# A change to a kernel

A Trainium2 kernel in Tile. Each change is traced through the code before it is run; then its result is given, and at the end why.

## The inputs

From the reference program:

~~~python
kernel_name = 'mk_rec_standalone_d1_rec_eca47e'
def setup_inputs(seed: int = 0):
    np.random.seed(seed)
    _w = jnp.asarray
    def _rec_inputs():
        import jax
        import jax.numpy as jnp
        _rk = jax.random.key(seed)
        r_x = -0.000520686 + 1.00062 * jax.random.normal(jax.random.fold_in(_rk, 1), (4096, 32, 16), jnp.float32)
        return r_x
    r_x = _rec_inputs()
    def _L0_rec_setup():
        import jax, jax.numpy as jnp
        import numpy as np
        EPS = 1e-05
        ROWS, FIELDS, EMB = (4096, 32, 16)
        def _batchnorm(h, gamma, beta):
            mean = jnp.mean(h, axis=(0, 2), keepdims=True)
            var = jnp.var(h, axis=(0, 2), keepdims=True)
            return (h - mean) * jax.lax.rsqrt(var + EPS) * gamma[None, :, None] + beta[None, :, None]
        def _cin_layer(out, x, W, b, gamma, beta):
            r, _, e = x.shape
            h = jnp.einsum('rne,rfe->rnfe', out, x).reshape(r, -1, e)
            h = jnp.einsum('rce,oc->roe', h, W) + b[None, :, None]
            return _batchnorm(h, gamma, beta)
        key = jax.random.key(seed)
        k = jax.random.split(key, 5)
        x = jax.random.normal(k[0], (ROWS, FIELDS, EMB), dtype=jnp.float32)
        W1 = jax.random.normal(k[1], (128, 1024), dtype=jnp.float32) * (1.0 / np.sqrt(1024))
        b1 = jax.random.normal(k[2], (128,), dtype=jnp.float32) * 0.01
        W2 = jax.random.normal(k[3], (128, 2048), dtype=jnp.float32) * (1.0 / np.sqrt(2048))
        b2 = jax.random.normal(k[4], (128,), dtype=jnp.float32) * 0.01
        g1 = jnp.ones((128,), jnp.float32)
        beta1 = jnp.zeros((128,), jnp.float32)
        g2 = jnp.ones((128,), jnp.float32)
        beta2 = jnp.zeros((128,), jnp.float32)
        return {'x': x, 'W1': W1, 'b1': b1, 'g1': g1, 'beta1': beta1, 'W2': W2, 'b2': b2, 'g2': g2, 'beta2': beta2}
    _L0_rec_all = _L0_rec_setup()
    _L0_rec_in = {k: v for k, v in _L0_rec_all.items() if k in ('W1', 'b1', 'g1', 'beta1', 'W2', 'b2', 'g2', 'beta2', )}
    del _L0_rec_all
    return {
        "r_x": r_x,
        "L0_rec_W1": _L0_rec_in["W1"],
        "L0_rec_b1": _L0_rec_in["b1"],
        "L0_rec_g1": _L0_rec_in["g1"],
        "L0_rec_beta1": _L0_rec_in["beta1"],
        "L0_rec_W2": _L0_rec_in["W2"],
        "L0_rec_b2": _L0_rec_in["b2"],
        "L0_rec_g2": _L0_rec_in["g2"],
        "L0_rec_beta2": _L0_rec_in["beta2"],
    }
~~~

## The kernel

This version passes the check below.

~~~python
from contextlib import ExitStack
import concourse.bass as bass
import concourse.tile as tile
from concourse import mybir
from concourse._compat import with_exitstack
FP = mybir.dt.float32
AF = mybir.ActivationFunctionType
ALU = mybir.AluOpType
AX = mybir.AxisListType
P = 128
ROWS, FIELDS, EMB = 4096, 32, 16
SITES = ROWS * EMB
T = 1024
NT = SITES // T
BLK = 512
NB = SITES // BLK
KEEP = 64
EPS = 1e-5
OFF_A, OFF_B, OFF_D = (1, 1), (0, 5), (18, -3)
XROWS = 50
SB = 8
def fields(off):
    return [
        (off[0] + (2 * gh + gl) * off[1] + i) % FIELDS
        for gh in range(2) for i in range(FIELDS) for gl in range(2)
    ]
def pairs():
    a, b, d = (fields(o) for o in (OFF_A, OFF_B, OFF_D))
    c = b[64:] + b[:64]
    return [list(zip(*xy)) for xy in ((a, b), (a, d), (c, d), (b, d))]
SQUARES = next(m for m, c in enumerate(pairs()) if any(n == f for n, f in c))
def segments(widths, t):
    c = 0
    for w in widths.get(t, [T]):
        yield c, w
        c += w
@with_exitstack
def tile_cin(ctx: ExitStack, tc: tile.TileContext, x, w1, w2, wl, bn, sel, out):
    nc = tc.nc
    const = ctx.enter_context(tc.tile_pool(name="const", bufs=1))
    dram = ctx.enter_context(tc.tile_pool(name="dram", bufs=1, space=bass.MemoryType.DRAM))
    psum = ctx.enter_context(tc.tile_pool(name="psum", bufs=3, space=bass.MemoryType.PSUM))
    psmall = ctx.enter_context(tc.tile_pool(name="psmall", bufs=1, space=bass.MemoryType.PSUM))
    w1_sb = const.tile([P, 4, P], FP, tag="w1", name="w1_sb")
    w1m_sb = const.tile([P, 4, P], FP, tag="w1m", name="w1m_sb")
    nc.scalar.dma_start(w1_sb, w1[0])
    nc.scalar.dma_start(w1m_sb, w1[1])
    bn_sb = const.tile([P, 6], FP, tag="bn", name="bn_sb")
    nc.scalar.dma_start(bn_sb, bn)
    b1, g1, beta1, b2, g2, beta2 = (bn_sb[:, k : k + 1] for k in range(6))
    wl_sb = const.tile([P, SB, P], FP, tag="wl", name="wl_sb")
    wlm_sb = const.tile([P, P], FP, tag="wlm", name="wlm_sb")
    wlh_sb = const.tile([P, P], FP, tag="wlh", name="wlh_sb")
    selm = const.tile([P, SB + 1], FP, tag="selm", name="selm")
    nc.scalar.dma_start(wlh_sb, bass.AP(wl.tensor, wl.offset, [[P, 16], [0, SB], [1, P]]))
    nc.scalar.dma_start(wlm_sb, bass.AP(wl.tensor, wl.offset + 16 * P, [[P, 16], [0, SB], [1, P]]))
    nc.scalar.dma_start(selm, sel[:, 4 * P :])
    w2_sb = const.tile([P, 16, P], FP, tag="w2", name="w2_sb")
    sel_sb = const.tile([KEEP, 4, P], FP, tag="sel", name="sel_sb")
    for m in range(4):
        if m == SQUARES:
            nc.vector.scalar_tensor_tensor(
                w1_sb[:, m, :], w1m_sb[:, m, :], selm[:, SB : SB + 1], w1_sb[:, m, :], ALU.mult, ALU.add
            )
        else:
            nc.vector.tensor_tensor(w1_sb[:, m, :], w1_sb[:, m, :], w1m_sb[:, m, :], ALU.add)
    nc.vector.tensor_tensor(wlh_sb, wlh_sb, wlm_sb, ALU.add)
    for g in range(SB):
        nc.vector.tensor_scalar(wl_sb[:, g, :], wlh_sb, selm[:, g : g + 1], None, ALU.mult)
    d1 = const.tile([P, ROWS], FP, tag="d1", name="d1")
    stats1 = const.tile([P, NB + 4, 6], FP, tag="stats1", name="stats1")
    def sums(ps, w, d, lo, row, stats, n):
        for k in range(0, w, BLK):
            e = min(k + BLK, w)
            nc.vector.bn_stats(stats[:, n, :], ps[:, k:e])
            n += 1
        nc.vector.tensor_reduce(
            d[lo:, row : row + w // EMB],
            ps[lo:, :w].rearrange("p (r e) -> p r e", e=EMB),
            AX.X,
            ALU.add,
        )
        return n
    def batchnorm(stats, n, bias, gamma, beta, l):
        mv = const.tile([P, 2], FP, tag=f"mv{l}", name=f"mv{l}")
        nc.vector.bn_aggr(mv, stats[:, :n, :].rearrange("p a b -> p (a b)"))
        ve = const.tile([P, 1], FP, tag=f"ve{l}", name=f"ve{l}")
        nc.vector.tensor_scalar(ve, mv[:, 1:2], EPS, None, ALU.add)
        sd = const.tile([P, 1], FP, tag=f"sd{l}", name=f"sd{l}")
        nc.scalar.activation(sd, ve, AF.Sqrt)
        mean = const.tile([P, 1], FP, tag=f"mean{l}", name=f"mean{l}")
        nc.vector.tensor_tensor(mean, mv[:, 0:1], bias, ALU.add)
        r = const.tile([P, 1], FP, tag=f"r{l}", name=f"r{l}")
        nc.vector.reciprocal(r, sd)
        c = const.tile([P, 1], FP, tag=f"c{l}", name=f"c{l}")
        nc.vector.tensor_scalar(c, r, r, ve, ALU.mult, ALU.mult)
        nc.vector.tensor_scalar(c, c, -0.5, 1.5, ALU.mult, ALU.add)
        ss = const.tile([P, 3], FP, tag=f"ss{l}", name=f"ss{l}")
        nc.vector.tensor_scalar(ss[:, 0:1], r, c, gamma, ALU.mult, ALU.mult)
        ms = const.tile([P, 1], FP, tag=f"ms{l}", name=f"ms{l}")
        nc.vector.tensor_tensor(ms, mean, ss[:, 0:1], ALU.mult)
        nc.vector.tensor_tensor(ss[:, 1:2], beta, ms, ALU.subtract)
        bs = const.tile([P, 1], FP, tag=f"bs{l}", name=f"bs{l}")
        nc.vector.scalar_tensor_tensor(bs, bias, ss[:, 0:1], ss[:, 1:2], ALU.mult, ALU.add)
        nc.vector.tensor_scalar(ss[:, 2:3], bs, float(EMB), None, ALU.mult)
        return ss
    WIDTHS1 = {0: [256, 256, 512], NT - 1: [512, 256, 256]}
    h = [dram.tile([KEEP, T], FP, tag=f"h{t}", name=f"h{t}") for t in range(NT)]
    n1 = 0
    with ExitStack() as l1:
        apool = l1.enter_context(tc.tile_pool(name="apool", bufs=3))
        xpool = l1.enter_context(tc.tile_pool(name="xpool", bufs=3))
        lpool = l1.enter_context(tc.tile_pool(name="lpool", bufs=2))
        zlpool = l1.enter_context(tc.tile_pool(name="zlpool", bufs=2))
        zpool = l1.enter_context(tc.tile_pool(name="zpool", bufs=4))
        kpool = l1.enter_context(tc.tile_pool(name="kpool", bufs=3))
        zls = {}
        def leftover(t, c0, w):
            l = lpool.tile([P, 2, T], FP, tag="l", name="l")
            for k in range(2):
                nc.sync.dma_start(
                    l[:, k, :w],
                    bass.AP(
                        x.tensor, x.offset + (t * XROWS + 16 * k) * T + c0, [[T, 16], [XROWS * T, SB], [1, w]]
                    ),
                )
            z = zls[t][1]
            nc.vector.tensor_tensor(z[:, c0 : c0 + w], l[:, 0, :w], l[:, 1, :w], ALU.mult)
        for t in range(NT):
            if t % SB == 0:
                zls = {t: (t, zlpool.tile([P, T], FP, tag="zl", name="zl"))}
            zl = zls[t - t % SB][1]
            for c0, w in segments(WIDTHS1, t):
                a = apool.tile([P, T], FP, tag="a", name="a")
                cbd = xpool.tile([P, 3, T], FP, tag="x", name="cbd")
                for dst, off in ((a[:, :w], OFF_A), (cbd[:, 1, :w], OFF_B), (cbd[:, 2, :w], OFF_D)):
                    for gh in range(2):
                        nc.sync.dma_start(
                            dst[KEEP * gh : KEEP * (gh + 1)],
                            bass.AP(
                                x.tensor,
                                x.offset + (t * XROWS + off[0] + 2 * gh * off[1]) * T + c0,
                                [[T, FIELDS], [off[1] * T, 2], [1, w]],
                            ),
                        )
                if t == 0:
                    leftover(t, c0, w)
                elif t % SB == 0:
                    leftover(t, 0, T)
                nc.scalar.copy(cbd[:KEEP, 0, :w], cbd[KEEP:, 1, :w])
                nc.scalar.copy(cbd[KEEP:, 0, :w], cbd[:KEEP, 1, :w])
                zs = []
                for one, two in ((a[:, :w], cbd[:, 1:3, :w]), (cbd[:, 2, :w], cbd[:, 0:2, :w])):
                    z = zpool.tile([P, 2, T], FP, tag="z", name="z")
                    nc.vector.tensor_tensor(
                        z[:, :, :w], one.unsqueeze(1).to_broadcast([P, 2, w]), two, ALU.mult
                    )
                    zs += [z[:, 0, :w], z[:, 1, :w]]
                ps = psum.tile([P, T], FP, tag="ps", name="ps")
                for k in range(0, w, BLK):
                    e = min(k + BLK, w)
                    for m in range(4):
                        nc.tensor.matmul(ps[:, k:e], w1_sb[:, m, :], zs[m][:, k:e], start=(m == 0), stop=False)
                    nc.tensor.matmul(
                        ps[:, k:e], wl_sb[:, t % SB, :], zl[:, c0 + k : c0 + e], start=False, stop=True
                    )
                kt = kpool.tile([KEEP, T], FP, tag="k", name="kt")
                nc.scalar.activation(kt[:, :w], ps[:KEEP, :w], AF.Identity, bias=b1[:KEEP])
                nc.scalar.dma_start(h[t][:, c0 : c0 + w], kt[:, :w])
                n1 = sums(ps, w, d1, KEEP, (t * T + c0) // EMB, stats1, n1)
            if t == 0:
                nc.scalar.dma_start(w2_sb, w2)
                nc.scalar.dma_start(sel_sb, sel[:KEEP, : 4 * P])
    ss1 = batchnorm(stats1, n1, b1, g1, beta1, 1)
    ps_ss = psmall.tile([P, 4, 2], FP, tag="ss", name="ps_ss")
    for i in range(4):
        nc.tensor.matmul(ps_ss[:, i, :], sel_sb[:, i, :], ss1[:KEEP, 0:2], start=True, stop=True)
    ssa = const.tile([P, 4, 2], FP, tag="ssa", name="ssa")
    nc.vector.tensor_copy(ssa, ps_ss)
    d2 = const.tile([P, ROWS], FP, tag="d2", name="d2")
    stats2 = const.tile([P, NB + 4, 6], FP, tag="stats2", name="stats2")
    n2 = 0
    WIDTHS2 = {0: [256, 256, 512], NT - 1: [512, 256, 256]}
    with ExitStack() as l2:
        bpool = l2.enter_context(tc.tile_pool(name="bpool", bufs=2))
        npool = l2.enter_context(tc.tile_pool(name="npool", bufs=10))
        zpool = l2.enter_context(tc.tile_pool(name="zpool2", bufs=4))
        for t in range(NT):
            for c0, w in segments(WIDTHS2, t):
                b = bpool.tile([P, 4, T], FP, tag="b", name="b")
                nc.sync.dma_start(
                    b[:, :, :w],
                    bass.AP(x.tensor, x.offset + t * XROWS * T + c0, [[0, 16], [T, FIELDS], [1, w]]),
                )
                ps = psum.tile([P, T], FP, tag="ps", name="ps")
                for i in range(4):
                    src = h[t][16 * i : 16 * (i + 1), c0 : c0 + w]
                    a = npool.tile([P, T], FP, tag="a", name="a")
                    nc.sync.dma_start(a[:, :w], src.unsqueeze(1).to_broadcast([16, 8, w]))
                    nc.scalar.activation(
                        a[:, :w], a[:, :w], AF.Identity, scale=ssa[:, i, 0:1], bias=ssa[:, i, 1:2]
                    )
                    for g in range(2):
                        z = zpool.tile([P, 2, T], FP, tag="z", name="z")
                        nc.vector.tensor_tensor(
                            z[:, :, :w],
                            a[:, :w].unsqueeze(1).to_broadcast([P, 2, w]),
                            b[:, 2 * g : 2 * g + 2, :w],
                            ALU.mult,
                        )
                        for j in range(2):
                            m = 4 * i + 2 * g + j
                            for k in range(0, w, BLK):
                                e = min(k + BLK, w)
                                nc.tensor.matmul(
                                    ps[:, k:e], w2_sb[:, m, :], z[:, j, k:e], start=(m == 0), stop=(m == 15)
                                )
                n2 = sums(ps, w, d2, 0, (t * T + c0) // EMB, stats2, n2)
            if t == 1:
                nc.gpsimd.tensor_scalar(
                    d1[KEEP:], d1[KEEP:], ss1[KEEP:, 0:1], ss1[KEEP:, 2:3], ALU.mult, ALU.add
                )
                nc.scalar.dma_start(out[:KEEP], d1[KEEP:])
    ss2 = batchnorm(stats2, n2, b2, g2, beta2, 2)
    Q = ROWS // 4
    for q in range(4):
        o = d2[:, q * Q : (q + 1) * Q]
        nc.vector.tensor_scalar(o, o, ss2[:, 0:1], ss2[:, 2:3], ALU.mult, ALU.add)
        (nc.sync if q % 2 == 0 else nc.scalar).dma_start(out[KEEP:, q * Q : (q + 1) * Q], o)
def kernel(**inputs):
    import numpy as np
    import concourse.bacc as bacc
    from concourse.bass_utils import run_bass_kernel_spmd
    x = np.asarray(inputs["r_x"])
    w1 = np.asarray(inputs["L0_rec_W1"])
    w2 = np.asarray(inputs["L0_rec_W2"])
    xt = x.reshape(NT, T // EMB, FIELDS, EMB).transpose(0, 2, 1, 3).reshape(NT, FIELDS, T)
    xt = np.concatenate([xt, xt[:, : XROWS - FIELDS]], axis=1)
    w1nf = w1.reshape(P, FIELDS, FIELDS).transpose(1, 2, 0)
    idx = np.array(pairs()).transpose(2, 1, 0)
    w1t = np.stack([w1nf[idx[0], idx[1]], w1nf[idx[1], idx[0]]])
    i = np.arange(16)
    wlt = np.stack([w1nf[i, i + 16], w1nf[i + 16, i]])
    w2t = np.ascontiguousarray(w2.reshape(P, 4, 16, 8, 4).transpose(2, 3, 1, 4, 0)).reshape(P, 16, P)
    bn = np.stack(
        [np.asarray(inputs[f"L0_rec_{k}"]) for k in ("b1", "g1", "beta1", "b2", "g2", "beta2")], axis=1
    )
    sel = np.zeros((P, 4 * P + SB + 1), np.float32)
    for i in range(4):
        for p in range(P):
            sel[16 * i + p // 8, i * P + p] = 1.0
    sel[np.arange(P), 4 * P + np.arange(P) % SB] = 1.0
    sel[:, 4 * P + SB] = [n != f for n, f in pairs()[SQUARES]]
    nc = bacc.Bacc("TRN2", target_bir_lowering=False, num_devices=1)
    arrays, args = {}, []
    for name, a in (("x", xt), ("w1", w1t), ("w2", w2t), ("wl", wlt), ("bn", bn), ("sel", sel)):
        a = np.ascontiguousarray(a)
        arrays[f"in_{name}"] = a
        args.append(
            nc.dram_tensor(f"in_{name}", a.shape, mybir.dt.from_np(a.dtype), kind="ExternalInput").ap()
        )
    out = nc.dram_tensor("out", (KEEP + P, ROWS), FP, kind="ExternalOutput").ap()
    with tile.TileContext(nc) as tc:
        tile_cin(tc, *args, out)
    r = run_bass_kernel_spmd(nc, [arrays], core_ids=[0])
    return np.ascontiguousarray(r.results[0]["out"].T)
~~~

## The check

Each version is built for the chip and then run in the instruction-level simulator with its race detector on. The run must end, and the outputs must be finite and agree with the reference within bounds. A version can fail by a data race, a semaphore race, a deadlock, NaN or inf, wrong values, a read of memory that it has not written, or a refusal by the build. The simulator fills memory that was never written with NaN and refuses most reads of bytes that still belong to an earlier tile. Tile gives a tile its slot at its first write; tiles of one tag take their slots in the order in which the code first writes them, while other ready work may be reordered; a deadlock over slots is found when the kernel is built.

## Change 1, to the kernel above

~~~diff
--- before.py
+++ after.py
@@ -4,6 +4,7 @@
 from concourse import mybir
 from concourse._compat import with_exitstack
 FP = mybir.dt.float32
+BF = mybir.dt.bfloat16
 AF = mybir.ActivationFunctionType
 ALU = mybir.AluOpType
 AX = mybir.AxisListType
@@ -13,12 +14,14 @@
 T = 1024
 NT = SITES // T
 BLK = 512
-NB = SITES // BLK
 KEEP = 64
 EPS = 1e-5
 OFF_A, OFF_B, OFF_D = (1, 1), (0, 5), (18, -3)
 XROWS = 50
 SB = 8
+PARTS = [(0, 3), (48, 3), (96, 2)]
+FIRST1, LAST1 = [512, 512], [512, 512]
+FIRST2, LAST2 = [256, 256, 512], [512, 256, 256]
 def fields(off):
     return [
         (off[0] + (2 * gh + gl) * off[1] + i) % FIELDS
@@ -29,204 +32,325 @@
     c = b[64:] + b[:64]
     return [list(zip(*xy)) for xy in ((a, b), (a, d), (c, d), (b, d))]
 SQUARES = next(m for m, c in enumerate(pairs()) if any(n == f for n, f in c))
-def segments(widths, t):
-    c = 0
-    for w in widths.get(t, [T]):
-        yield c, w
-        c += w
+def segments(first, last):
+    found = []
+    for t in range(NT):
+        c = 0
+        for w in first if t == 0 else last if t == NT - 1 else [T]:
+            found.append((t, c, w))
+            c += w
+    return found
+def blocks(w):
+    return [slice(k, min(k + BLK, w)) for k in range(0, w, BLK)]
 @with_exitstack
 def tile_cin(ctx: ExitStack, tc: tile.TileContext, x, w1, w2, wl, bn, sel, out):
     nc = tc.nc
     const = ctx.enter_context(tc.tile_pool(name="const", bufs=1))
     dram = ctx.enter_context(tc.tile_pool(name="dram", bufs=1, space=bass.MemoryType.DRAM))
-    psum = ctx.enter_context(tc.tile_pool(name="psum", bufs=3, space=bass.MemoryType.PSUM))
-    psmall = ctx.enter_context(tc.tile_pool(name="psmall", bufs=1, space=bass.MemoryType.PSUM))
-    w1_sb = const.tile([P, 4, P], FP, tag="w1", name="w1_sb")
-    w1m_sb = const.tile([P, 4, P], FP, tag="w1m", name="w1m_sb")
-    nc.scalar.dma_start(w1_sb, w1[0])
-    nc.scalar.dma_start(w1m_sb, w1[1])
-    bn_sb = const.tile([P, 6], FP, tag="bn", name="bn_sb")
-    nc.scalar.dma_start(bn_sb, bn)
-    b1, g1, beta1, b2, g2, beta2 = (bn_sb[:, k : k + 1] for k in range(6))
-    wl_sb = const.tile([P, SB, P], FP, tag="wl", name="wl_sb")
-    wlm_sb = const.tile([P, P], FP, tag="wlm", name="wlm_sb")
-    wlh_sb = const.tile([P, P], FP, tag="wlh", name="wlh_sb")
-    selm = const.tile([P, SB + 1], FP, tag="selm", name="selm")
-    nc.scalar.dma_start(wlh_sb, bass.AP(wl.tensor, wl.offset, [[P, 16], [0, SB], [1, P]]))
-    nc.scalar.dma_start(wlm_sb, bass.AP(wl.tensor, wl.offset + 16 * P, [[P, 16], [0, SB], [1, P]]))
-    nc.scalar.dma_start(selm, sel[:, 4 * P :])
-    w2_sb = const.tile([P, 16, P], FP, tag="w2", name="w2_sb")
-    sel_sb = const.tile([KEEP, 4, P], FP, tag="sel", name="sel_sb")
-    for m in range(4):
+    psum = ctx.enter_context(tc.tile_pool(name="psum", bufs=4, space=bass.MemoryType.PSUM))
+    xpool = ctx.enter_context(tc.tile_pool(name="xpool", bufs=4))
+    rpool = ctx.enter_context(tc.tile_pool(name="rpool", bufs=9))
+    ppool = ctx.enter_context(tc.tile_pool(name="ppool", bufs=2))
+    qpool = ctx.enter_context(tc.tile_pool(name="qpool", bufs=4))
+    zpool = ctx.enter_context(tc.tile_pool(name="zpool", bufs=6))
+    ctx.enter_context(tc.manual_schedule())
+    def ctile(name, shape, dtype=FP):
+        return const.tile(shape, dtype, tag=name, name=name)
+    def xat(t, row, col, dims):
+        return bass.AP(x.tensor, x.offset + (t * XROWS + row) * T + col, dims)
+    w1_sb = ctile("w1", [P, 4, P])
+    w1m_sb = ctile("w1m", [P, 4, P])
+    small = ctile("small", [P, 10 + SB])
+    w2_sb = ctile("w2", [P, 16, P])
+    sel_sb = ctile("sel", [KEEP, P + 8])
+    wl1_sb = ctile("wl1", [P, P], BF)
+    wl2_sb = ctile("wl2", [P, SB, P], BF)
+    d1 = const.tile([P, ROWS // 2], FP, tag="d", name="d1")
+    columns = [small[:, k : k + 1] for k in range(10 + SB)]
+    (b1, g1, beta1, b2, g2, beta2, unequal), part, mine = columns[:7], columns[7:10], columns[10:]
+    def pair_weights(m):
         if m == SQUARES:
             nc.vector.scalar_tensor_tensor(
-                w1_sb[:, m, :], w1m_sb[:, m, :], selm[:, SB : SB + 1], w1_sb[:, m, :], ALU.mult, ALU.add
+                w1_sb[:, m, :], w1m_sb[:, m, :], unequal, w1_sb[:, m, :], ALU.mult, ALU.add
             )
         else:
             nc.vector.tensor_tensor(w1_sb[:, m, :], w1_sb[:, m, :], w1m_sb[:, m, :], ALU.add)
-    nc.vector.tensor_tensor(wlh_sb, wlh_sb, wlm_sb, ALU.add)
-    for g in range(SB):
-        nc.vector.tensor_scalar(wl_sb[:, g, :], wlh_sb, selm[:, g : g + 1], None, ALU.mult)
-    d1 = const.tile([P, ROWS], FP, tag="d1", name="d1")
-    stats1 = const.tile([P, NB + 4, 6], FP, tag="stats1", name="stats1")
-    def sums(ps, w, d, lo, row, stats, n):
-        for k in range(0, w, BLK):
-            e = min(k + BLK, w)
-            nc.vector.bn_stats(stats[:, n, :], ps[:, k:e])
-            n += 1
+    def split(value, first, second, third, rest):
+        nc.scalar.copy(first, value)
+        nc.vector.tensor_tensor(rest, value, first, ALU.subtract)
+        yield
+        nc.scalar.copy(second, rest)
+        nc.vector.tensor_tensor(third, rest, second, ALU.subtract)
+        yield
+    def leftover_weights():
+        wl_sb = rpool.tile([P, T], FP, tag="r", name="wl")[:, : 4 * P].rearrange("p (a b c) -> p a b c", a=2, b=2)
+        nc.gpsimd.dma_start(wl_sb, wl)
+        yield
+        w = rpool.tile([P, T], FP, tag="r", name="wlw")[:, : 2 * P].rearrange("p (a c) -> p a c", a=2)
+        rest = rpool.tile([P, T], FP, tag="r", name="wlr")[:, : 2 * P].rearrange("p (a c) -> p a c", a=2)
+        p = qpool.tile([P, T], BF, tag="q", name="wlp")[:, : 6 * P].rearrange("p (k a c) -> p k a c", k=3, a=2)
+        nc.vector.tensor_tensor(w, wl_sb[:, :, 0, :], wl_sb[:, :, 1, :], ALU.add)
+        yield from split(w, p[:, 0], p[:, 1], p[:, 2], rest)
+        nc.vector.tensor_scalar(wl1_sb, p[:, 0, 0], part[0], None, ALU.mult)
+        for k in (1, 2):
+            nc.vector.scalar_tensor_tensor(wl1_sb, p[:, k, 0], part[k], wl1_sb, ALU.mult, ALU.add)
+        for g in range(SB):
+            nc.vector.tensor_scalar(wl2_sb[:, g, :], p[:, 2, 1], mine[g], None, ALU.mult)
+        yield
+    count = {}
+    def statistics(ps, w, stats):
+        for b in blocks(w):
+            n = count.get(id(stats), 0)
+            nc.vector.bn_stats(stats[:, n, :], ps[:, b])
+            count[id(stats)] = n + 1
+    def sums(d, row, h):
+        w = h.shape[1]
         nc.vector.tensor_reduce(
-            d[lo:, row : row + w // EMB],
-            ps[lo:, :w].rearrange("p (r e) -> p r e", e=EMB),
-            AX.X,
-            ALU.add,
-        )
-        return n
-    def batchnorm(stats, n, bias, gamma, beta, l):
-        mv = const.tile([P, 2], FP, tag=f"mv{l}", name=f"mv{l}")
-        nc.vector.bn_aggr(mv, stats[:, :n, :].rearrange("p a b -> p (a b)"))
-        ve = const.tile([P, 1], FP, tag=f"ve{l}", name=f"ve{l}")
+            d[:, row : row + w // EMB], h.rearrange("p (r e) -> p r e", e=EMB), AX.X, ALU.add
+        )
+    def batchnorm(stats, bias, gamma, beta, l, between):
+        mv, ve, sd, r, rg, c, mean = (
+            ctile(f"{n}{l}", [P, 2 if n == "mv" else 1]) for n in ("mv", "ve", "sd", "r", "rg", "c", "mean")
+        )
+        ss = ctile(f"ss{l}", [P, 3])
+        nc.vector.bn_aggr(mv, stats.rearrange("p a b -> p (a b)"))
         nc.vector.tensor_scalar(ve, mv[:, 1:2], EPS, None, ALU.add)
-        sd = const.tile([P, 1], FP, tag=f"sd{l}", name=f"sd{l}")
         nc.scalar.activation(sd, ve, AF.Sqrt)
-        mean = const.tile([P, 1], FP, tag=f"mean{l}", name=f"mean{l}")
-        nc.vector.tensor_tensor(mean, mv[:, 0:1], bias, ALU.add)
-        r = const.tile([P, 1], FP, tag=f"r{l}", name=f"r{l}")
+        nc.vector.tensor_scalar(mean, mv[:, 0:1], bias, -1.0, ALU.add, ALU.mult)
+        between()
         nc.vector.reciprocal(r, sd)
-        c = const.tile([P, 1], FP, tag=f"c{l}", name=f"c{l}")
         nc.vector.tensor_scalar(c, r, r, ve, ALU.mult, ALU.mult)
+        nc.vector.tensor_scalar(rg, r, gamma, None, ALU.mult)
         nc.vector.tensor_scalar(c, c, -0.5, 1.5, ALU.mult, ALU.add)
-        ss = const.tile([P, 3], FP, tag=f"ss{l}", name=f"ss{l}")
-        nc.vector.tensor_scalar(ss[:, 0:1], r, c, gamma, ALU.mult, ALU.mult)
-        ms = const.tile([P, 1], FP, tag=f"ms{l}", name=f"ms{l}")
-        nc.vector.tensor_tensor(ms, mean, ss[:, 0:1], ALU.mult)
-        nc.vector.tensor_tensor(ss[:, 1:2], beta, ms, ALU.subtract)
-        bs = const.tile([P, 1], FP, tag=f"bs{l}", name=f"bs{l}")
-        nc.vector.scalar_tensor_tensor(bs, bias, ss[:, 0:1], ss[:, 1:2], ALU.mult, ALU.add)
-        nc.vector.tensor_scalar(ss[:, 2:3], bs, float(EMB), None, ALU.mult)
+        nc.vector.tensor_tensor(ss[:, 0:1], rg, c, ALU.mult)
+        nc.vector.scalar_tensor_tensor(ss[:, 1:2], mean, ss[:, 0:1], beta, ALU.mult, ALU.add)
         return ss
-    WIDTHS1 = {0: [256, 256, 512], NT - 1: [512, 256, 256]}
     h = [dram.tile([KEEP, T], FP, tag=f"h{t}", name=f"h{t}") for t in range(NT)]
-    n1 = 0
-    with ExitStack() as l1:
-        apool = l1.enter_context(tc.tile_pool(name="apool", bufs=3))
-        xpool = l1.enter_context(tc.tile_pool(name="xpool", bufs=3))
-        lpool = l1.enter_context(tc.tile_pool(name="lpool", bufs=2))
-        zlpool = l1.enter_context(tc.tile_pool(name="zlpool", bufs=2))
-        zpool = l1.enter_context(tc.tile_pool(name="zpool", bufs=4))
-        kpool = l1.enter_context(tc.tile_pool(name="kpool", bufs=3))
-        zls = {}
-        def leftover(t, c0, w):
-            l = lpool.tile([P, 2, T], FP, tag="l", name="l")
-            for k in range(2):
+    segs = segments(FIRST1, LAST1)
+    N = len(segs)
+    stats1 = const.tile([P, sum(len(blocks(w)) for *_, w in segs), 6], FP, tag="stats", name="stats1")
+    xs, zs, pss, ls, ps3, qs, ds = {}, {}, {}, {}, {}, {}, {}
+    def load1(s):
+        t, c0, w = segs[s]
+        xt = xs[s] = xpool.tile([P, 4, T], FP, tag="x", name="xt")
+        for k, off in ((0, OFF_A), (2, OFF_B), (3, OFF_D)):
+            for gh in range(2):
                 nc.sync.dma_start(
-                    l[:, k, :w],
-                    bass.AP(
-                        x.tensor, x.offset + (t * XROWS + 16 * k) * T + c0, [[T, 16], [XROWS * T, SB], [1, w]]
-                    ),
+                    xt[KEEP * gh : KEEP * (gh + 1), k, :w],
+                    xat(t, off[0] + 2 * gh * off[1], c0, [[T, FIELDS], [off[1] * T, 2], [1, w]]),
                 )
-            z = zls[t][1]
-            nc.vector.tensor_tensor(z[:, c0 : c0 + w], l[:, 0, :w], l[:, 1, :w], ALU.mult)
-        for t in range(NT):
-            if t % SB == 0:
-                zls = {t: (t, zlpool.tile([P, T], FP, tag="zl", name="zl"))}
-            zl = zls[t - t % SB][1]
-            for c0, w in segments(WIDTHS1, t):
-                a = apool.tile([P, T], FP, tag="a", name="a")
-                cbd = xpool.tile([P, 3, T], FP, tag="x", name="cbd")
-                for dst, off in ((a[:, :w], OFF_A), (cbd[:, 1, :w], OFF_B), (cbd[:, 2, :w], OFF_D)):
-                    for gh in range(2):
-                        nc.sync.dma_start(
-                            dst[KEEP * gh : KEEP * (gh + 1)],
-                            bass.AP(
-                                x.tensor,
-                                x.offset + (t * XROWS + off[0] + 2 * gh * off[1]) * T + c0,
-                                [[T, FIELDS], [off[1] * T, 2], [1, w]],
-                            ),
-                        )
-                if t == 0:
-                    leftover(t, c0, w)
-                elif t % SB == 0:
-                    leftover(t, 0, T)
-                nc.scalar.copy(cbd[:KEEP, 0, :w], cbd[KEEP:, 1, :w])
-                nc.scalar.copy(cbd[KEEP:, 0, :w], cbd[:KEEP, 1, :w])
-                zs = []
-                for one, two in ((a[:, :w], cbd[:, 1:3, :w]), (cbd[:, 2, :w], cbd[:, 0:2, :w])):
-                    z = zpool.tile([P, 2, T], FP, tag="z", name="z")
-                    nc.vector.tensor_tensor(
-                        z[:, :, :w], one.unsqueeze(1).to_broadcast([P, 2, w]), two, ALU.mult
+    def load_leftover(t, c0, w):
+        ls[t, c0] = [rpool.tile([P, T], FP, tag="r", name="l") for _ in range(2)]
+        for k, l in enumerate(ls[t, c0]):
+            nc.sync.dma_start(l[:, :w], xat(t, 16 * k, c0, [[XROWS * T, SB], [T, 16], [1, w]]))
+    def leftover(t, c0, w):
+        if t not in ps3:
+            ps3[t] = ppool.tile([P, 3, T], BF, tag="p3", name="p3")
+        p3 = ps3[t][:, :, c0 : c0 + w]
+        l, m = (one[:, :w] for one in ls.pop((t, c0)))
+        nc.vector.tensor_tensor(l, l, m, ALU.mult)
+        yield from split(l, p3[:, 0], p3[:, 1], p3[:, 2], m)
+    def spread(s):
+        t, c0, w = segs[s]
+        q = qs[s] = qpool.tile([P, T], BF, tag="q", name="q")
+        g = 16 * (t % SB)
+        for k, (row, copies) in enumerate(PARTS):
+            src = ps3[t - t % SB][g : g + 16, k, c0 : c0 + w]
+            nc.sync.dma_start(
+                q[row : row + 16 * copies, :w], src.unsqueeze(1).to_broadcast([16, copies, w])
+            )
+    def turn(s):
+        xt, w = xs[s], segs[s][2]
+        nc.scalar.copy(xt[:KEEP, 1, :w], xt[KEEP:, 2, :w])
+        nc.scalar.copy(xt[KEEP:, 1, :w], xt[:KEEP, 2, :w])
+    def products1(s):
+        xt, w = xs.pop(s), segs[s][2]
+        zs[s] = []
+        for u, (one, two) in enumerate(((0, slice(2, 4)), (3, slice(1, 3)))):
+            z = zpool.tile([P, 2, T], FP, tag="z", name="z")
+            if s == 0:
+                for k in range(2):
+                    pair_weights(2 * u + k)
+                    nc.vector.tensor_tensor(z[:, k, :w], xt[:, one, :w], xt[:, two, :w][:, k, :], ALU.mult)
+            else:
+                nc.vector.tensor_tensor(
+                    z[:, :, :w], xt[:, one, :w].unsqueeze(1).to_broadcast([P, 2, w]), xt[:, two, :w], ALU.mult
+                )
+            zs[s] += [z[:, 0, :], z[:, 1, :]]
+    def matmul1(s):
+        ps = pss[s] = psum.tile([P, T], FP, tag="ps", name="ps")
+        for b in blocks(segs[s][2]):
+            for m, z in enumerate(zs[s]):
+                nc.tensor.matmul(ps[:, b], w1_sb[:, m, :], z[:, b], start=(m == 0), stop=False)
+        del zs[s]
+    def matmul1_leftover(s):
+        t, c0, w = segs[s]
+        ps, q, p3 = pss[s], qs.pop(s), ps3[t - t % SB][:, 2, c0 : c0 + w]
+        for b in blocks(w):
+            nc.tensor.matmul(ps[:, b], wl1_sb, q[:, b], start=False, stop=False)
+            nc.tensor.matmul(ps[:, b], wl2_sb[:, t % SB, :], p3[:, b], start=False, stop=True)
+    def finish1(s):
+        t, c0, w = segs[s]
+        ps = pss.pop(s)
+        statistics(ps, w, stats1)
+        kt = rpool.tile([P, T], FP, tag="r", name="kt")
+        nc.scalar.activation(kt[:KEEP, :w], ps[:KEEP, :w], AF.Identity, bias=b1[:KEEP])
+        nc.gpsimd.dma_start(h[t][:, c0 : c0 + w], kt[:KEEP, :w])
+        half, odd = t // 2, t % 2
+        if not odd and c0 == 0:
+            ds[half] = rpool.tile([P, T], FP, tag="r", name="dt")
+        nc.scalar.activation(
+            ds[half][KEEP * odd : KEEP * (odd + 1), c0 : c0 + w], ps[KEEP:, :w], AF.Identity, bias=b1[KEEP:]
+        )
+    def sums1(s):
+        t, c0, w = segs[s]
+        if t % 2 and c0 + w == T:
+            sums(d1, t // 2 * (T // EMB), ds.pop(t // 2))
+    segs2 = segments(FIRST2, LAST2)
+    N2 = len(segs2)
+    bs, rs = {}, {}
+    def load2(s):
+        t, c0, w = segs2[s]
+        bs[s] = xpool.tile([P, 4, T], FP, tag="x", name="b")
+        nc.sync.dma_start(bs[s][:, :, :w], xat(t, 0, c0, [[0, 16], [T, FIELDS], [1, w]]))
+        for i in range(4):
+            r = rs[s, i] = rpool.tile([P, T], FP, tag="r", name="r")
+            src = h[t][16 * i : 16 * (i + 1), c0 : c0 + w]
+            nc.sync.dma_start(r[:, :w], src.unsqueeze(1).to_broadcast([16, 8, w]))
+    one = ctile("one", [P, 1])
+    nc.vector.memset(one, 1.0)
+    nc.scalar.activation(one, one, AF.Sqrt)
+    nc.gpsimd.dma_start(w1_sb[:, 0, :], w1[0, :, 0, :])
+    nc.gpsimd.dma_start(w1m_sb[:, 0, :], w1[1, :, 0, :])
+    nc.gpsimd.dma_start(w1_sb[:, 1:, :], w1[0, :, 1:, :])
+    nc.gpsimd.dma_start(w1m_sb[:, 1:, :], w1[1, :, 1:, :])
+    nc.gpsimd.dma_start(small, bn)
+    weights = leftover_weights()
+    next(weights)
+    lead = len(FIRST1)
+    load1(0)
+    load_leftover(*segs[0])
+    load1(1)
+    load_leftover(*segs[1])
+    turn(0)
+    products1(0)
+    parts = [leftover(*segs[s]) for s in range(lead)]
+    for _ in range(3):
+        next(weights, None)
+        next(parts[0], None)
+    spread(0)
+    turn(1)
+    products1(1)
+    list(parts[1])
+    spread(1)
+    load1(2)
+    turn(2)
+    parts = iter(())
+    for s in range(N):
+        t, c0, w = segs[s]
+        if s + 3 < N:
+            load1(s + 3)
+        if t % SB == 2 and t + 6 < NT:
+            load_leftover(t + 6, 0, T)
+            parts = leftover(t + 6, 0, T)
+        if s >= 1 and s + 2 < N:
+            spread(s + 2)
+        if s == 0:
+            spread(2)
+        if 12 <= t < 20:
+            m = 2 * (t - 12)
+            nc.sync.dma_start(w2_sb[:, m : m + 2, :], w2[:, m : m + 2, :])
+        if t == 20:
+            nc.sync.dma_start(sel_sb, sel)
+        if s == N - 2:
+            load2(0)
+        if s >= 1 and s + 2 < N:
+            turn(s + 2)
+        if s >= 1 and s + 1 < N:
+            products1(s + 1)
+        if t % SB in (3, 4, 5):
+            next(parts, None)
+        matmul1(s)
+        if s + 1 == lead:
+            for k in range(lead):
+                matmul1_leftover(k)
+        elif s >= lead:
+            matmul1_leftover(s)
+        if s >= 1:
+            finish1(s - 1)
+            sums1(s - 1)
+    finish1(N - 1)
+    ss1 = batchnorm(stats1, b1, g1, beta1, 1, lambda: sums1(N - 1))
+    ssm = ctile("ssm", [KEEP, 4, 2])
+    nc.vector.tensor_tensor(
+        ssm,
+        ss1[:KEEP, 0:2].unsqueeze(1).to_broadcast([KEEP, 4, 2]),
+        sel_sb[:, P:].rearrange("p (i k) -> p i k", k=2),
+        ALU.mult,
+    )
+    ps_ss = psum.tile([P, T], FP, tag="ps", name="ps_ss")
+    nc.tensor.matmul(ps_ss[:, :8], sel_sb[:, :P], ssm.rearrange("p i k -> p (i k)"), start=True, stop=True)
+    ssa = ctile("ssa", [P, 4, 2])
+    nc.vector.tensor_copy(ssa.rearrange("p i k -> p (i k)"), ps_ss[:, :8])
+    def normalize(s, i):
+        r, w = rs[s, i], segs2[s][2]
+        nc.scalar.activation(r[:, :w], r[:, :w], AF.Identity, scale=ssa[:, i, 0:1], bias=ssa[:, i, 1:2])
+    def unit2(s, i, g):
+        w = segs2[s][2]
+        ps, r, b = pss[s], rs[s, i], bs[s]
+        z = zpool.tile([P, 2, T], FP, tag="z", name="z")
+        nc.vector.tensor_tensor(
+            z[:, :, :w], r[:, :w].unsqueeze(1).to_broadcast([P, 2, w]), b[:, 2 * g : 2 * g + 2, :w], ALU.mult
+        )
+        for j in range(2):
+            m = 4 * i + 2 * g + j
+            for k in blocks(w):
+                nc.tensor.matmul(ps[:, k], w2_sb[:, m, :], z[:, j, k], start=(m == 0), stop=(m == 15))
+    def sums2(s):
+        t, c0, w = segs2[s]
+        sums(d2, (t * T + c0) // EMB, pss.pop(s)[:, :w])
+    for i in range(4):
+        normalize(0, i)
+    for s in range(N2):
+        pss[s] = psum.tile([P, T], FP, tag="ps", name="ps")
+        if s + 1 < N2:
+            load2(s + 1)
+        for i in range(4):
+            for g in range(2):
+                unit2(s, i, g)
+            if s + 1 < N2:
+                normalize(s + 1, i)
+            if i == 1 and s >= 1:
+                if s == 1:
+                    d2 = const.tile([P, ROWS], FP, tag="d2", name="d2")
+                    stats2 = const.tile(
+                        [P, sum(len(blocks(w)) for *_, w in segs2), 6], FP, tag="stats", name="stats2"
                     )
-                    zs += [z[:, 0, :w], z[:, 1, :w]]
-                ps = psum.tile([P, T], FP, tag="ps", name="ps")
-                for k in range(0, w, BLK):
-                    e = min(k + BLK, w)
-                    for m in range(4):
-                        nc.tensor.matmul(ps[:, k:e], w1_sb[:, m, :], zs[m][:, k:e], start=(m == 0), stop=False)
-                    nc.tensor.matmul(
-                        ps[:, k:e], wl_sb[:, t % SB, :], zl[:, c0 + k : c0 + e], start=False, stop=True
+                statistics(pss[s - 1], segs2[s - 1][2], stats2)
+                sums2(s - 1)
+            if s == 0 and i == 0:
+                direct = ctile("direct", [P, 2])
+                for odd in range(2):
+                    to = slice(KEEP * odd, KEEP * (odd + 1))
+                    nc.vector.tensor_copy(direct[to, 0:1], ss1[KEEP:, 0:1])
+                    nc.vector.tensor_scalar(direct[to, 1:2], ss1[KEEP:, 1:2], float(EMB), None, ALU.mult)
+                nc.gpsimd.tensor_scalar(d1, d1, direct[:, 0:1], direct[:, 1:2], ALU.mult, ALU.add)
+                for odd in range(2):
+                    nc.gpsimd.dma_start(
+                        out[:KEEP].rearrange("p (t o r) -> p t o r", o=2, r=T // EMB)[:, :, odd, :],
+                        d1[KEEP * odd : KEEP * (odd + 1)].rearrange("p (t r) -> p t r", r=T // EMB),
                     )
-                kt = kpool.tile([KEEP, T], FP, tag="k", name="kt")
-                nc.scalar.activation(kt[:, :w], ps[:KEEP, :w], AF.Identity, bias=b1[:KEEP])
-                nc.scalar.dma_start(h[t][:, c0 : c0 + w], kt[:, :w])
-                n1 = sums(ps, w, d1, KEEP, (t * T + c0) // EMB, stats1, n1)
-            if t == 0:
-                nc.scalar.dma_start(w2_sb, w2)
-                nc.scalar.dma_start(sel_sb, sel[:KEEP, : 4 * P])
-    ss1 = batchnorm(stats1, n1, b1, g1, beta1, 1)
-    ps_ss = psmall.tile([P, 4, 2], FP, tag="ss", name="ps_ss")
-    for i in range(4):
-        nc.tensor.matmul(ps_ss[:, i, :], sel_sb[:, i, :], ss1[:KEEP, 0:2], start=True, stop=True)
-    ssa = const.tile([P, 4, 2], FP, tag="ssa", name="ssa")
-    nc.vector.tensor_copy(ssa, ps_ss)
-    d2 = const.tile([P, ROWS], FP, tag="d2", name="d2")
-    stats2 = const.tile([P, NB + 4, 6], FP, tag="stats2", name="stats2")
-    n2 = 0
-    WIDTHS2 = {0: [256, 256, 512], NT - 1: [512, 256, 256]}
-    with ExitStack() as l2:
-        bpool = l2.enter_context(tc.tile_pool(name="bpool", bufs=2))
-        npool = l2.enter_context(tc.tile_pool(name="npool", bufs=10))
-        zpool = l2.enter_context(tc.tile_pool(name="zpool2", bufs=4))
-        for t in range(NT):
-            for c0, w in segments(WIDTHS2, t):
-                b = bpool.tile([P, 4, T], FP, tag="b", name="b")
-                nc.sync.dma_start(
-                    b[:, :, :w],
-                    bass.AP(x.tensor, x.offset + t * XROWS * T + c0, [[0, 16], [T, FIELDS], [1, w]]),
-                )
-                ps = psum.tile([P, T], FP, tag="ps", name="ps")
-                for i in range(4):
-                    src = h[t][16 * i : 16 * (i + 1), c0 : c0 + w]
-                    a = npool.tile([P, T], FP, tag="a", name="a")
-                    nc.sync.dma_start(a[:, :w], src.unsqueeze(1).to_broadcast([16, 8, w]))
-                    nc.scalar.activation(
-                        a[:, :w], a[:, :w], AF.Identity, scale=ssa[:, i, 0:1], bias=ssa[:, i, 1:2]
-                    )
-                    for g in range(2):
-                        z = zpool.tile([P, 2, T], FP, tag="z", name="z")
-                        nc.vector.tensor_tensor(
-                            z[:, :, :w],
-                            a[:, :w].unsqueeze(1).to_broadcast([P, 2, w]),
-                            b[:, 2 * g : 2 * g + 2, :w],
-                            ALU.mult,
-                        )
-                        for j in range(2):
-                            m = 4 * i + 2 * g + j
-                            for k in range(0, w, BLK):
-                                e = min(k + BLK, w)
-                                nc.tensor.matmul(
-                                    ps[:, k:e], w2_sb[:, m, :], z[:, j, k:e], start=(m == 0), stop=(m == 15)
-                                )
-                n2 = sums(ps, w, d2, 0, (t * T + c0) // EMB, stats2, n2)
-            if t == 1:
-                nc.gpsimd.tensor_scalar(
-                    d1[KEEP:], d1[KEEP:], ss1[KEEP:, 0:1], ss1[KEEP:, 2:3], ALU.mult, ALU.add
-                )
-                nc.scalar.dma_start(out[:KEEP], d1[KEEP:])
-    ss2 = batchnorm(stats2, n2, b2, g2, beta2, 2)
-    Q = ROWS // 4
-    for q in range(4):
-        o = d2[:, q * Q : (q + 1) * Q]
+    statistics(pss[N2 - 1], segs2[-1][2], stats2)
+    ss2 = batchnorm(stats2, b2, g2, beta2, 2, lambda: sums2(N2 - 1))
+    bs2 = ctile("bs2", [P, 1])
+    nc.vector.scalar_tensor_tensor(bs2, b2, ss2[:, 0:1], ss2[:, 1:2], ALU.mult, ALU.add)
+    nc.vector.tensor_scalar(ss2[:, 2:3], bs2, float(EMB), None, ALU.mult)
+    c = 0
+    for q, n in enumerate((256, 768, 1024, 1024, 1024)):
+        o = d2[:, c : c + n]
         nc.vector.tensor_scalar(o, o, ss2[:, 0:1], ss2[:, 2:3], ALU.mult, ALU.add)
-        (nc.sync if q % 2 == 0 else nc.scalar).dma_start(out[KEEP:, q * Q : (q + 1) * Q], o)
+        (nc.sync if q % 2 == 0 else nc.scalar).dma_start(out[KEEP:, c : c + n], o)
+        c += n
 def kernel(**inputs):
     import numpy as np
     import concourse.bacc as bacc
@@ -239,18 +363,23 @@
     w1nf = w1.reshape(P, FIELDS, FIELDS).transpose(1, 2, 0)
     idx = np.array(pairs()).transpose(2, 1, 0)
     w1t = np.stack([w1nf[idx[0], idx[1]], w1nf[idx[1], idx[0]]])
-    i = np.arange(16)
-    wlt = np.stack([w1nf[i, i + 16], w1nf[i + 16, i]])
+    p = np.arange(P)
+    i1 = np.concatenate([np.repeat(np.arange(16), copies) for _, copies in PARTS])
+    k1 = np.concatenate([np.tile(np.arange(copies), 16) for _, copies in PARTS])
+    wlt = np.stack([np.stack([w1nf[i, i + 16], w1nf[i + 16, i]], axis=1) for i in (i1, p % 16)], axis=1)
     w2t = np.ascontiguousarray(w2.reshape(P, 4, 16, 8, 4).transpose(2, 3, 1, 4, 0)).reshape(P, 16, P)
+    rows = np.zeros((P, 4 + SB), np.float32)
+    rows[:, 0] = [n != f for n, f in pairs()[SQUARES]]
+    rows[p, 1 + k1] = 1.0
+    rows[p, 4 + p // 16] = 1.0
     bn = np.stack(
         [np.asarray(inputs[f"L0_rec_{k}"]) for k in ("b1", "g1", "beta1", "b2", "g2", "beta2")], axis=1
     )
-    sel = np.zeros((P, 4 * P + SB + 1), np.float32)
-    for i in range(4):
-        for p in range(P):
-            sel[16 * i + p // 8, i * P + p] = 1.0
-    sel[np.arange(P), 4 * P + np.arange(P) % SB] = 1.0
-    sel[:, 4 * P + SB] = [n != f for n, f in pairs()[SQUARES]]
+    bn = np.concatenate([bn, rows], axis=1)
+    n = np.arange(KEEP)
+    sel = np.zeros((KEEP, P + 8), np.float32)
+    sel[:, :P] = n[:, None] % 16 == p // 8
+    sel[:, P:] = n[:, None] // 16 == np.arange(8) // 2
     nc = bacc.Bacc("TRN2", target_bir_lowering=False, num_devices=1)
     arrays, args = {}, []
     for name, a in (("x", xt), ("w1", w1t), ("w2", w2t), ("wl", wlt), ("bn", bn), ("sel", sel)):
~~~

### Trace

1. Hunks in order.
- Header: adds `BF` and `PARTS`, drops `NB`, adds width lists. `segments` becomes a list and `blocks` gives column slices.
- Pools: `psum` has 4 bufs. `xpool` 4, `rpool` 9, `ppool` 2, `qpool` 4 and `zpool` 6 are all opened on `ctx`, with `manual_schedule`.
- Constants: `w1`, `w1m`, `small`, `w2`, `sel`, `wl1`, `wl2`, and `d1` under tag `d`.
- Leftover products are split into three bf16 parts. `wl1_sb` and `wl2_sb` are built by a generator.
- `batchnorm`: reordered, takes `between`, uses small const tags.
- Layer 1: software pipeline with dictionaries and DRAM tiles `h{t}`.
- Layer 2: `load2`, `normalize`, `unit2`. `d2` (tag `d2`) and `stats2` (tag `stats`) are made at `s == 1`.
- Tail: five output pieces. Host: new `wl`, `bn` and `sel` arrays.

2. Startup generators. Are the weights written before `matmul1_leftover(0)`? `next(weights)` issues the load. Loop trip 1 does the add and the first half of `split`, trip 2 the second half, trip 3 writes `wl1_sb` and `wl2_sb`. `parts[0]` finishes its two halves in trips 1 and 2, so `spread(0)` reads written parts. `list(parts[1])` precedes `spread(1)`.

3. Split algebra. `PARTS` rows 0-47, 48-95 and 96-127 hold x parts 0, 1 and 2 with 3, 3 and 2 copies. Column `1 + k1` picks weight parts 0-2, 0-2 and 0-1. The missing term, third part times third part, is `wl2_sb[:, t % SB, :]` against `p3[:, 2]`, masked by `p // 16`. `load_leftover` uses `[[XROWS * T, SB], [T, 16], [1, w]]`, so partition 16g+i is site tile g, field i. All nine products are present, and rows 0..127 are filled.

4. Layer 1 loop. `N` = 2+62+2 = 66, with s = t+1 in the middle. At s=0: `load1(3)`, `spread(2)`, `matmul1(0)`. At s=1: `load1(4)`, `spread(3)`, `turn(3)`, `products1(2)`, `matmul1(1)`, then both leftovers since `s + 1 == lead`, then `finish1(0)`. At s=3 (t=2), `load_leftover(8, 0, T)`; its halves run at t=3 and 4. `spread` for t=8 is issued at t=6, after both. The third `p3` (t=16) is first written at t=11, after the last use of the first at t=7. The last trip s=65 does `matmul1`, its leftover and `finish1(64)`; `finish1(65)` follows.

5. PSUM. One `ps` is 4096 bytes, two banks; four fill eight banks. `ps_ss` shares the tag. At most two or three are live, and each group's start and stop lie in its own bank. Mixed fp32 and bf16 matmuls never mix dtypes within one instruction.

6. `rpool` slots. At startup `wl`, `wlw`, `wlr` and four `l` tiles make 7. In the steady state there are one `dt`, the `kt` tiles and two `l`. `load2(0)` at s=64 takes four beside one `dt` and the `kt` tiles. In layer 2, four of s and four of s+1 make 8 of 9. Every use that frees an older slot is issued earlier, so no cycle shows.

7. Statistics and outputs. `stats1` has 128 entries and layer 1 writes 2+124+2 = 128. `stats2` has 3+124+3 = 130, all written before `bn_aggr`. `d1` holds 32 halves of 64 columns. `sums1(65)` runs inside `between`, before the GpSimd scaling. Mean is stored negated, and `ss[:, 1:2]` becomes beta minus mean times scale. `d1` includes the bias, so `direct` uses 16 times the shift; layer 2 adds the bias through `bs2`. Output pieces 256+768+3·1024 = 4096. The values hold.

8. Operand legality. GpSimd touches only `d1` and `direct` in SBUF. PSUM reads are by VectorE and ScalarE, the compute operands start at partition 0 or 64, and DMA never names PSUM.

9. Space. Every pool now lives together to the end, so the total per partition can be formed.
- `xpool`: 4·(4·1024·4) = 65536.
- `rpool`: 9·4096 = 36864.
- `ppool`: 2·(3·1024·2) = 12288.
- `qpool`: 4·2048 = 8192.
- `zpool`: 6·8192 = 49152.
Sum 172032.

10. Const pool. `w1` 2048, `w1m` 2048, `small` 18·4 = 72 padded to 96, `w2` 8192, `sel` 136·4 = 544, `wl1` 256, `wl2` 2048: 15232. Tag `d`: 2048·4 = 8192. Tag `stats`: the larger, 130·24 = 3120, padded to 3136. Tag `d2`: 4096·4 = 16384. Small tags: eight per batchnorm, twice, plus `one`, `ssm`, `ssa`, `direct` and `bs2`, 21·32 = 672. Total 15232+8192+3136+16384+672 = 43616.

11. Grand total 172032+43616 = 215648 bytes. The Trainium skill's SBUF page gives 224 KiB active less 16 KiB descriptor scratch, about 208 KiB or 212992 bytes. The excess is 2656 bytes. Without any padding it is still above by more than 1900.

12. Does anything bring the total down? Without `offset=`, tags share slots only when equal, and `tag="d"` and `tag="d2"` differ, so `d1` and `d2` both count although `d1` is finished about when `d2` begins. `const` has one buffer per tag and closes with `ctx`. The DRAM tiles `h{t}` take no SBUF. Nothing printed frees a pool early. The first passing kernel released its layer 1 pools before layer 2; here none is released.

13. Weighing. Order, slots and arithmetic close. The space total stands above the usable size on every schedule and would be met at build time, before any instruction runs. The remaining doubt is the exact figure the builder uses for the limit, since "about 208 KiB" is rounded. The forecast is a refusal for lack of SBUF.

Verdict before the run: the build refuses it (chance of passing: 14 in 100).

### Result

The version was refused by the build.

~~~text
ValueError: Not enough space for pool "zpool" with 48 kb per partition, max_allocated=0 in MemoryType.SB. There was 45.25 kb per partition left
  Pool allocated at kernel.py:55
  line 393, in kernel: tile_cin(tc, *args, out)
~~~

## Trying a fix

Steps 9 to 12 of the trace found this fault: `zpool` needs 48 kb where 45.25 are left, so 2.75 are missing. The separate tag `d2` costs 16384 bytes beside tag `d`'s 8192; one shared tag saves 8192, as `stats` already does.

~~~diff
--- before.py
+++ after.py
@@ -323,5 +323,5 @@
             if i == 1 and s >= 1:
                 if s == 1:
-                    d2 = const.tile([P, ROWS], FP, tag="d2", name="d2")
+                    d2 = const.tile([P, ROWS], FP, tag="d", name="d2")
                     stats2 = const.tile(
                         [P, sum(len(blocks(w)) for *_, w in segs2), 6], FP, tag="stats", name="stats2"
~~~

Tag `d` grows to 16384 bytes and `d2` goes, so 53.25 kb remain for the 48 of `zpool`. The new risk is a slot wait: `d2` is first written at `s == 1`, after the scaling and both output DMAs of `d1`, issued at `s == 0`. None of these needs `d2`, so no cycle forms. A second fault hidden by the refusal remains possible in the rewritten pipeline. Chance of passing: 88 in 100.

The patched version passed the check.

The run confirms that the shared tag frees enough space and brings neither a deadlock nor a race in the simulator; the patched version was not run on a chip. The patch cures the fault. It gives up the overlap of `d2`'s first write with `d1`'s scaling and output DMAs, and keeps every working buffer of the change. One buffer fewer in `rpool` would free 4096 bytes, also enough for the space, but it was not tried, and whether the order of slots would still close with eight buffers is not shown.

## Why change 1 failed

SBUF pools that are open together must fit in the usable bytes of one partition, and a pool holds its buffers until its scope closes. The Trainium skill's SBUF page gives about 208 KiB. The first passing kernel opened its working pools on `l1` and `l2`, so those of layer 1 closed before layer 2 needed space. Counted from 212992 bytes, the trace's sums come 160 bytes short of what the builder found missing, and the printed text does not explain them.

On a chip. The build refuses this version, so no program exists and nothing reaches a chip.

The trace in hindsight. The forecast was right. Steps 9 to 11 decided it by adding the pools in bytes; 172032, 43616 and 215648 recount correctly, and step 12 pointed at the two tags.

Step 11 says "The excess is 2656 bytes"; by the message it is 49152 - 46336 = 2816. Step 8 says "GpSimd touches only `d1` and `direct` in SBUF"; that holds for its compute, but `nc.gpsimd.dma_start` also moves `w1_sb`, `w1m_sb`, `small`, the `wl` tile and `kt`.

The result settles the doubt in step 13 about the exact limit, to within 160 bytes. The patched version, with all six `zpool` buffers, bears out the closed checks of order, slots and values in the simulator. No step rested on left-out lines.

To carry over. When a change adds or enlarges tiles or buffers, or keeps pools open longer, add all SBUF pools that are open together, every tag at its largest tile times its buffer count, in bytes per partition, against the usable size of about 208 KiB.
